# A change to a kernel

A Trainium2 kernel in raw Bass. Each change is traced through the code before it is run; then its result is given, and at the end why.

## The inputs

The reference program's inputs, by name, type and shape:

~~~text
x: float32 [8, 512, 256]
ctx_1024: float32 [8, 1024, 256]
mask_1x1xSxS2_bk1: bool [1, 1, 512, 1024]
L0_xattn_w_q: float32 [256, 1024]
L0_xattn_w_k: float32 [256, 1024]
L0_xattn_w_v: float32 [256, 1024]
L0_xattn_w_o: float32 [1024, 256]
L0_ffn_kernel: float32 [256, 256]
L0_ffn_bias: float32 [256]
L0_ffn_a: float32 [256, 16]
L0_ffn_b: float32 [16, 256]
~~~

## The kernel

This version passes the check below. Parts that the changes do not touch are left out, as marked.

~~~python
import concourse.bass as bass
from concourse import mybir
from contextlib import ExitStack
fp32 = mybir.dt.float32
fp16 = mybir.dt.float16
i32 = mybir.dt.int32
u8 = mybir.dt.uint8
ALU = mybir.AluOpType
ACT = mybir.ActivationFunctionType
AX = mybir.AxisListType
P = 128
EPS = 1e-5
QMAX = 7.0
ROUND = 1.5 * 2.0 ** 23
LOWEST = -3.0e38
MASKED = -1.0e30
WINDOW = 160
REST = WINDOW - P
GROUP = P // REST
WS = 64.0
def xattn_ffn(nc, x, ctx_in, mask, w_q, w_k, w_v, w_o, kern, bias, lora_a, lora_b, out):
    B, S, D = x.shape
    K = ctx_in.shape[1]
    HD = w_q.shape[1]
    DH = 64
    H = HD // DH
    R = lora_a.shape[1]
    ST, KT, DT, HT = S // P, K // P, D // P, HD // P
    NG = H // GROUP
    PV_BEHIND, HALF_BUFS, TURN_BUFS = 3, 3, 4
    SCALE = DH ** -0.5
    F_EXP = SCALE / (WS * WS)
# ... lines 33 to 40 left out
    with es:
        def sb(name, shape, dt=fp32):
            return es.enter_context(nc.sbuf_tensor(name, shape, dt))
        def sem(name):
            return es.enter_context(nc.semaphore(name))
# ... lines 46 to 63 left out
        ARENA = 186 * 1024
        arena = sb("arena", [P, ARENA // 4])
        class Layout:
            def __init__(self):
                self.at = 0
            def take(self, shape, dt=fp32):
                n = 1
                for s in shape:
                    n *= s
                words = n if dt in (fp32, i32) else n // 2
                a = arena[:, self.at:self.at + words]
                self.at += words
                assert self.at * 4 <= ARENA, self.at * 4
                if dt != fp32:
                    a = a.bitcast(dt)
                names = [f"a{i}" for i in range(len(shape))]
                if len(shape) == 1:
                    return a
                return a.rearrange(f"p ({' '.join(names)}) -> p {' '.join(names)}",
                                   **{m: s for m, s in zip(names[1:], shape[1:])})
        g = Layout()
        wq = g.take([DT, HD])
        wk = g.take([DT, HD])
# ... lines 87 to 113 left out
        g_y = g.take([2, D])
        f = Layout()
        f_q = [f.take([2, HT, S], fp16) for _ in range(2)]
        f_raw = Layout()
        f_raw.at = f.at // 4
        raw_q = f_raw.take([DT * HD])
        raw_k, raw_v = f_raw.take([DT * HD]), f_raw.take([DT * HD])
# ... lines 121 to 139 left out
        vs_lo = f.take([H, DH + 1], fp16)
        an = Layout()
        an.at = f.at
        mask_h = an.take([ST, K], fp16)
        key_no = an.take([K], fp16)
        key_left = an.take([K], fp16)
        key_end = an.take([K], fp16)
        scratch = an.take([K], fp16)
        probs = [f.take([GROUP, WINDOW]) for _ in range(2)]
        p_half = [f.take([3, GROUP, P], fp16) for _ in range(HALF_BUFS)]
        pT = [f.take([3, GROUP, P], fp16) for _ in range(TURN_BUFS)]
        neg_max = [f.take([GROUP]) for _ in range(2)]
        inv_sum = [f.take([GROUP]) for _ in range(2)]
        f_raw.at = f.at
        raw_w = [raw_q, raw_k, raw_v, f_raw.take([DT * HD])]
        attn = [f.take([HD]) for _ in range(2)]
        lora_at = Layout()
        lora_at.at = f.at
        lora = lora_at.take([DT, D])
        oT_hi = f.take([HT, P], fp16)
        oT_lo = f.take([HT, P], fp16)
        x1 = f.take([D])
        x1b = [f.take([D]) for _ in range(2)]
        x2 = f.take([D])
        x2T_hi = f.take([DT, P], fp16)
        x2T_lo = f.take([DT, P], fp16)
        spare = mask_u8.rearrange("p t k -> p (t k)").bitcast(fp32).rearrange("p (i d) -> p i d", d=D)
        x_res, y = spare[:, 0:2], spare[:, 2:4]
        ln_stats = f.take([ST, 6])
        ln_mv = f.take([ST, 2])
        ln_var = f.take([ST])
        ln_rstd = f.take([ST])
        ln_minus = f.take([ST])
        ln_shift = f.take([ST])
        t_stats = f.take([6])
        t_mv = f.take([2])
        t_var = f.take([1])
        t_minus = f.take([1])
        t_rstd = f.take([1])
        t_shift = f.take([1])
        MIXED, FIRST, END, START, T0, T1, T2, SLOT, HEAD = 0, 1, 2, 3, 4, 5, 6, 8, 10
        KEEP, REST_KEEP, REST_ROW, LEAD, SHORT = 11, 12, 13, 14, 15
        ps_a = es.enter_context(nc.psum_tensor("ps_a", [P, 2, 1024], fp32))
        gp_s = ps_a
        ps_b = [es.enter_context(nc.psum_tensor(f"ps_b{i}", [P, 512], fp32)) for i in range(4)]
        gp_t = ps_b[0:2]
        gp_o, gp_w = ps_b[2], ps_b[3]
        p_scores = [ps_a[:, i, :].rearrange("p (i n) -> p i n", i=2) for i in range(2)]
        p_max = [p_scores[i][:, 0, 2 * WINDOW:2 * WINDOW + GROUP] for i in range(2)]
        p_out = ps_b[0]
        p_lora, p_bias = ps_b[0], ps_a[:, 1, 512:1024]
        p_item = ps_b[1:4]
        p_max_row, p_max_all = ps_a[0:1, 1, 0:P], ps_a[:, 1, 256:257]
        ident_made = sem("ident_made")
        consts_made = sem("consts_made")
        w_loaded = sem("w_loaded")
# ... lines 196 to 210 left out
        lora_copied = sem("lora_copied")
# ... lines 212 to 215 left out
        ffn_made = sem("ffn_made")
# ... lines 217 to 244 left out
        split_hi = sem("split_hi")
        split_lo = [sem(f"split_lo{i}") for i in range(4)]
        scaled = sem("scaled")
        ffn_split = sem("ffn_split")
# ... lines 249 to 259 left out
        item_made = sem("item_made")
        item_hi = sem("item_hi")
        item_done = sem("item_done")
        scored = sem("scored")
        max_made = sem("max_made")
# ... lines 265 to 279 left out
        ITEMS = []
# ... lines 281 to 293 left out
        NI = len(ITEMS)
        assert NI % 2 == 0
        NU = ST * H
        TAIL = 5
        def item_evacuation(eng, kind, i, j, src, copy, scale_copy):
            if kind == "xT":
                return copy(g_xT[:, i, :], src[:, :])
            if kind == "cT":
                return copy(g_cT[:, i, j * 512:(j + 1) * 512], src[:, :])
            if kind == "q":
                return scale_copy(g_qT[:, i, :], src[:, :])
            if kind == "k":
                return copy(g_kT[:, i, j * 512:(j + 1) * 512], src[:, :])
            n = 512 // DH
            return copy(g_v[:, i, j * n:(j + 1) * n, 0:DH], src[:, :].rearrange("p (h d) -> p h d", h=n))
        NS = ST * NG
        NT = B * ST
        LAST = B * NS
        SLOTS = LAST + 3 * NG
        LANES = 3
        QUADS = B // GROUP
        PROJ = [["c", "x0"], [], ["x1"], ["k0", "k1"],
                ["k2", "k3"], [], ["q0"], ["q1"],
                ["q2", "q3"], [], ["q4"], ["q5"],
                ["q6", "q7"], [], ["v0"], ["v1"]]
        QUAD_ITEMS = {5: "h", 7: "r0", 11: "r1"}
        FIRST_PROJ = [["c", "x0"], ["x1"], ["k0", "k1"], ["k2"],
                      ["k3", "q0"], ["q1"], ["q2"], ["q3", "q4"],
                      ["q5"], [], ["q6"], ["q7", "v0"],
                      ["v1"], [], [], []]
        DEEP = 4
        LATE = [[("n", 3)], [("w", 2)], [("f", 3), ("o0", 1)], [("o1", 1)]]
        K_TILES = 2
        AHEAD = ["x0", "x1"] + [f"q{i}" for i in range(6)]
        ALL_PROJ = AHEAD + ["h", "c", "q6", "k0", "q7", "k1", "k2", "k3", "v0", "v1", "r0", "r1"]
        SPLIT = ("o0", "o1", "n")
        def slot_items(k):
            proj = list((FIRST_PROJ if k < NS else PROJ)[k % NS]) if k < LAST - NS else []
            if k % (NS * GROUP) // NS == 2 and k < LAST - GROUP * NS and k % NS in QUAD_ITEMS:
                proj.append(QUAD_ITEMS[k % NS])
            late = [(name, k // NG - back) for name, back in LATE[k % NG] if 0 <= k // NG - back < NT]
            return proj, late
        items_at, hi_at = [len(ALL_PROJ)], [len(ALL_PROJ)]
        for k in range(SLOTS):
            proj, late = slot_items(k)
            assert len(proj) + len(late) <= LANES
            items_at.append(items_at[k] + len(proj) + len(late))
            hi_at.append(hi_at[k] + len(proj) + sum(name in SPLIT for name, _ in late))
        class Slot:
            def __init__(self, k):
                self.k = k
                self.u, self.batch, self.par = k % NS, k // NS, k // NS % 2
                self.t, self.g = self.u // NG, self.u % NG
                self.proj, self.late = slot_items(k)
                self.norm_ahead = k < LAST - 2 * NS
            def before(self):
                return Slot(self.k - 1)
            def bank(self, i):
                return (items_at[self.k] + i) % LANES
            def item(self, i, more=0):
                return items_at[self.k] + i + more
            def hi_item(self, i, more=0):
                return hi_at[self.k] + i + more
        class Start:
            k, batch, par, proj = -1, -1, 1, ALL_PROJ
            def item(self, i, more=0):
                return i + more
            hi_item = item
            def bank(self, i):
                return i % LANES
        W_ORDER = (0, 1, 2, 3)
        def split_low(eng, i):
            eng.wait_ge(scaled, W_ORDER.index(i) + 1)
            eng.tensor_tensor(w_lo[i], raw_w[i], w_hi[i], ALU.subtract).then_inc(split_lo[i], 1)
        def split_query_low(eng, part):
            def cols(w):
                return w.rearrange("p (t n) -> p t n", t=DT)[:, :, part * HD // 2:(part + 1) * HD // 2]
            eng.wait_ge(scaled, 1)
            eng.tensor_tensor(cols(w_lo[0]), cols(raw_w[0]), cols(w_hi[0]), ALU.subtract).then_inc(split_lo[0], 1)
        def ffn_grid(dve):
            def link(ins, done):
                ins.then_inc(ffn_steps, 1)
                dve.wait_ge(ffn_steps, done)
            dve.wait_ge(ffn_max_all, 1)
            link(nc.vector.tensor_scalar(ffn_scale[:, 2:3], ffn_scale[:, 1:2], 1.0 / QMAX, None, ALU.mult), 1)
            link(nc.vector.reciprocal(ffn_scale[:, 3:4], ffn_scale[:, 2:3]), 2)
            link(nc.vector.tensor_scalar(ffn_t[:, :, :], ffn_w[:, :, :], ffn_scale[:, 3:4], ROUND, ALU.mult, ALU.add), 3)
        def ffn_weights(dve):
            def link(ins, done):
                ins.then_inc(ffn_steps, 1)
                dve.wait_ge(ffn_steps, done)
            link(nc.vector.tensor_scalar(ffn_w[:, :, :], ffn_t[:, :, :], ROUND, QMAX, ALU.subtract, ALU.min), 4)
            link(nc.vector.tensor_scalar(ffn_t[:, :, :], ffn_w[:, :, :], -8.0, ffn_scale[:, 2:3], ALU.max, ALU.mult), 5)
            dve.wait_ge(lora_copied, 1)
            nc.vector.tensor_tensor(ffn_w[:, :, :], ffn_t[:, :, :], lora, ALU.add).then_inc(ffn_made, 1)
        def rest_ready(batch):
            quad = batch // GROUP
            if quad == 0:
                return ALL_PROJ.index("h") + 1
            k = (quad * GROUP - 2) * NS + next(u for u in QUAD_ITEMS if QUAD_ITEMS[u] == "h")
            return items_at[k] + slot_items(k)[0].index("h") + 1
        def values_ready(batch):
            quad = batch // GROUP
            if quad == 0:
                return ALL_PROJ.index("r1") + 1
            k = (quad * GROUP - 2) * NS + next(u for u in QUAD_ITEMS if QUAD_ITEMS[u] == "r1")
            return items_at[k] + slot_items(k)[0].index("r1") + 1
        def fast_sp(sp):
            def turn_probs(k):
                sp.wait_ge(p_lo_made, k + 1)
                if k >= TURN_BUFS:
                    sp.wait_ge(pv_made, k - TURN_BUFS + 1)
                sp.dma_start_transpose(
                    pT[k % TURN_BUFS].rearrange("p i h q -> p (i h) q"),
                    p_half[k % HALF_BUFS].rearrange("p i h q -> p (i h q)")).then_inc(turned[k % TURN_BUFS], 16)
            def rest_values(batch):
                sp.wait_ge(item_done, values_ready(batch))
                if batch >= 2:
                    sp.wait_ge(pv_made, (batch - 1) * NS)
                rows = slice(REST * (batch % GROUP), REST * (batch % GROUP + 1))
                for i, src in enumerate((vs_hi, vs_lo, vs_hi)):
                    sp.dma_start(vr[batch % 2][REST * i:REST * (i + 1)], src[rows]).then_inc(vr_loaded[batch % 2], 16)
            def slot(s):
                if s.k < LAST:
                    turn_probs(s.k)
                if s.k == 0:
                    sp.wait_ge(keep_made, 1)
                    sp.wait_ge(zeros_made, 5)
                    rest_values(0)
                if s.u == 4 and s.batch + 1 < B:
                    rest_values(s.batch + 1)
                if s.u == (4 if s.batch == 0 else 1) and s.norm_ahead:
                    sp.wait_ge(xn_made, ST * (s.batch + 2))
                    sp.dma_start(x_in, x_v[s.batch + 2]).then_inc(x_loaded, 16)
                tile = s.k // NG - 1
                if s.g == 2 and 0 <= tile < NT:
                    if tile >= 2:
                        sp.wait_ge(t_var_made, tile - 1)
                    sp.dma_start(x_res[:, tile % 2], xt_v[tile]).then_inc(res_loaded[tile % 2], 16)
                tile = s.k // NG - 3
                if s.g == 3 and 0 <= tile:
                    sp.wait_ge(out_made, tile + 1)
                    sp.dma_start(outt_v[tile], y[:, tile % 2]).then_inc(out_stored[tile % 2], 16)
            for k in range(SLOTS):
                slot(Slot(k))
            for i in range(2):
                sp.wait_ge(out_stored[i], 16 * (NT // 2 + 1))
        def gather(b):
                nc.gpsimd.indirect_dma_start(
                    out=c_in[b % 2], out_offset=None, in_=ctx_rows,
                    in_offset=bass.IndirectOffsetOnAxis(ap=key_rows[:, b, 0:1], axis=0)) \
                    .then_inc(gathered[b % 2], 16)
        def gather_rest(quad):
                nc.gpsimd.indirect_dma_start(
                    out=c_rest, out_offset=None, in_=ctx_rows,
                    in_offset=bass.IndirectOffsetOnAxis(ap=key_rows[:, quad, 1:2], axis=0)) \
                    .then_inc(rest_gathered, 16)
        def fast_pool(pool):
            def norm(n):
                pool.wait_ge(ln_var_made, n)
                nc.gpsimd.tensor_tensor(ln_rstd, ln_var, neg_half[:, :], ALU.pow).then_inc(ln_pow_made, 1)
                pool.wait_ge(ln_pow_made, n - 1)
                nc.gpsimd.tensor_tensor(ln_shift, ln_minus, ln_rstd, ALU.mult).then_inc(ln_rstd_made, 1)
            def rest_parts(i):
                return p_half[i][:, 2].rearrange("p e (c k) -> p e c k", c=P // REST)
            def split_probs(k):
                pool.wait_ge(exp_made, k + 1)
                if k >= HALF_BUFS:
                    old = k - HALF_BUFS
                    pool.wait_ge(turned[old % TURN_BUFS], 16 * (old // TURN_BUFS + 1))
                main, rest = probs[k % 2][:, :, 0:P], probs[k % 2][:, :, P:WINDOW]
                hi_main, lo_main = p_half[k % HALF_BUFS][:, 0], p_half[k % HALF_BUFS][:, 1]
                rests = rest_parts(k % HALF_BUFS)
                nc.gpsimd.tensor_copy(hi_main, main).then_inc(p_hi_made, 1)
                nc.gpsimd.tensor_copy(rests[:, :, 0:2, :], rest.unsqueeze(2).broadcast_to([P, GROUP, 2, REST])) \
                    .then_inc(p_hi_made, 1)
                pool.wait_ge(p_hi_made, 2 * k + 1)
                nc.gpsimd.tensor_tensor(lo_main, main, hi_main, ALU.subtract)
                pool.wait_ge(p_hi_made, 2 * k + 2)
                nc.gpsimd.tensor_tensor(rests[:, :, 2, :], rest, rests[:, :, 0, :], ALU.subtract).then_inc(p_lo_made, 1)
            gather(1)
            for i in range(HALF_BUFS):
                nc.gpsimd.memset(rest_parts(i)[:, :, 3, :], 0.0)
            split_low(nc.gpsimd, 3)
            norm(2)
            def slot(s):
                if s.k < LAST - 1:
                    split_probs(s.k)
                if s.k == LAST - 2:
                    split_probs(LAST - 1)
                tile = s.k // NG - 2
                if s.g == 2 and 0 <= tile < NT:
                    pool.wait_ge(t_var_made, tile + 1)
                    nc.gpsimd.tensor_tensor(t_rstd, t_var, neg_half[:, 0:1], ALU.pow).then_inc(t_pow_made, 1)
                    pool.wait_ge(t_pow_made, tile + 1)
                    nc.gpsimd.tensor_tensor(t_shift, t_minus, t_rstd, ALU.mult).then_inc(t_rstd_made, 1)
                    nc.gpsimd.tensor_tensor(x1b[tile % 2], x1, bias_all[:, :], ALU.add).then_inc(x1b_made, 1)
                if s.u == 1 and s.norm_ahead:
                    pool.wait_ge(item_made, ALL_PROJ.index("c") + 1 if s.batch == 0 else items_at[s.k - 1 - NS] + 1)
                    gather(s.batch + 2)
                if s.u == 2 and s.batch % GROUP == 1 and s.batch < B - GROUP:
                    pool.wait_ge(item_made, rest_ready(s.batch))
                    gather_rest(s.batch // GROUP + 1)
                if s.u == 11 and s.norm_ahead:
                    norm(s.batch + 3)
            for k in range(SLOTS):
                slot(Slot(k))
        def high(act, i):
            act.wait_ge(raw_loaded[i], 16)
            nc.scalar.activation(w_hi[i], raw_w[i], ACT.Copy, scale=WS).then_inc(split_hi, 1)
        def rescale(act, i):
            act.wait_ge(split_hi, W_ORDER.index(i) + 1)
            nc.scalar.activation(raw_w[i], raw_w[i], ACT.Copy, scale=WS).then_inc(scaled, 1)
        def fast_act(act):
            def item(s, i, name):
                par = 1 - s.par
                kind, j = name[0], int(name[1:] or 0)
                act.wait_ge(item_made, s.item(i, 1))
                bank = p_item[s.bank(i)]
                if kind == "c":
                    own = slice(REST * ((s.batch + 1) % GROUP), REST * ((s.batch + 1) % GROUP + 1))
                    ins = nc.scalar.activation(cT_hi[:, :, 0:P], bank[:, 0:D].rearrange("p (d k) -> p d k", d=DT),
                                               ACT.Copy)
                    act.wait_ge(item_done, rest_ready(s.batch + 1))
                    nc.scalar.activation(cT_hi[:, :, P:WINDOW], rT_hi[:, :, own], ACT.Copy)
                    ins = nc.scalar.activation(cT_lo[:, :, P:WINDOW], rT_lo[:, :, own], ACT.Copy)
                elif kind == "h":
                    ins = nc.scalar.activation(rT_hi, bank[:, 0:D].rearrange("p (d k) -> p d k", d=DT), ACT.Copy)
                elif kind == "x":
                    ins = nc.scalar.activation(xT_hi[:, j, :], bank[:, :], ACT.Copy)
                elif kind == "k":
                    a, z = K_TILES * j, K_TILES * (j + 1)
                    ins = nc.scalar.activation(
                        f_k[par][:, 0, a:z, :],
                        bank[:, 0:(z - a) * WINDOW].rearrange("p (m k) -> p m k", m=z - a), ACT.Copy)
                elif kind == "v":
                    n = H // 2
                    ins = nc.scalar.activation(v_hi[par][:, n * j:n * (j + 1), 0:DH],
                                               bank[:, :].rearrange("p (h d) -> p h d", h=n), ACT.Copy,
                                               scale=span[:, KEEP:KEEP + 1])
                elif kind == "r":
                    n = H // 2
                    if s.k >= 0:
                        for i in range(2):
                            act.wait_ge(vr_loaded[i], 16 * 3 * ((s.batch + 2) // 2))
                    ins = nc.scalar.activation(vs_hi[:, n * j:n * (j + 1), 0:DH],
                                               bank[:, :].rearrange("p (h d) -> p h d", h=n), ACT.Copy,
                                               scale=span[:, REST_KEEP:REST_KEEP + 1])
                else:
                    ins = nc.scalar.activation(f_q[par][:, 0, j, :], bank[:, :], ACT.Copy)
                ins.then_inc(item_hi, 1)
            def exps(k):
                act.wait_ge(max_made, k + 1)
                if k >= 2:
                    act.wait_ge(p_lo_made, k - 1)
                for h in range(GROUP):
                    ins = nc.scalar.activation(probs[k % 2][:, h, :],
                                               p_scores[k % 2][:, h % 2, h // 2 * WINDOW:(h // 2 + 1) * WINDOW],
                                               ACT.Exp, bias=neg_max[k % 2][:, h:h + 1], scale=F_EXP)
                ins.then_inc(exp_made, 1)
            def norm_apply(t, n):
                act.wait_ge(ln_rstd_made, n)
                nc.scalar.activation(xn[:, t, :], x_in[:, t, :], ACT.Identity, bias=ln_shift[:, t:t + 1],
                                     scale=ln_rstd[:, t:t + 1]).then_inc(xn_made, 1)
            def tail_item(s, i, name):
                act.wait_ge(item_made, s.item(i, 1))
                bank = p_item[s.bank(i)]
                if name == "n":
                    ins = nc.scalar.activation(x2T_hi.rearrange("p t q -> p (t q)"), bank[:, 0:D], ACT.Copy)
                else:
                    m = slice(HT // 2 * int(name[1]), HT // 2 * (int(name[1]) + 1))
                    ins = nc.scalar.activation(oT_hi[:, m, :].rearrange("p t q -> p (t q)"), bank[:, :], ACT.Copy)
                ins.then_inc(item_hi, 1)
            s = Start()
            for i, name in enumerate(ALL_PROJ):
                if i < len(AHEAD):
                    continue
                item(s, i, name)
                if name == "k0":
                    act.wait_ge(rows_made, 2)
                    for par in range(2):
                        nc.scalar.activation(v_hi[par][:, :, DH], ones_h[:, 0:H], ACT.Copy, scale=span[:, KEEP:KEEP + 1])
                    nc.scalar.activation(vs_hi[:, :, DH], ones_h[:, 0:H], ACT.Copy,
                                         scale=span[:, REST_KEEP:REST_KEEP + 1]).then_inc(keep_made, 1)
                if name == "k1":
                    exps(0)
                if name == "k3":
                    exps(1)
                if name in ("v1", "r1"):
                    half = int(name == "r1")
                    for t in range(ST // 2 * half, ST // 2 * (half + 1)):
                        norm_apply(t, 2)
                    exps(2 + half)
            def slot(s):
                for name, tile in s.late:
                    if name == "n":
                        act.wait_ge(t_rstd_made, tile + 1)
                        nc.scalar.activation(x2, x1, ACT.Identity, bias=t_shift[:, :], scale=t_rstd[:, :]) \
                            .then_inc(x2_made, 1)
                if DEEP - 1 <= s.k < LAST - 1:
                    exps(s.k + 1)
                if s.k == 4:
                    act.wait_ge(ffn_made, 1)
                    nc.scalar.activation(f_ffn_hi, ffn_w[:, :, :], ACT.Copy).then_inc(split_hi, 1)
                for i, name in enumerate(s.proj):
                    item(s, i, name)
                for i, (name, _) in enumerate(s.late):
                    if name in SPLIT:
                        tail_item(s, len(s.proj) + i, name)
                if s.norm_ahead and s.u >= NS - ST:
                    norm_apply(s.u - (NS - ST), s.batch + 3)
            for k in range(SLOTS):
                slot(Slot(k))
        def fast_dve(dve):
            links = [0]
            def link(ins):
                links[0] += 1
                ins.then_inc(f_chain, 1)
                dve.wait_ge(f_chain, links[0])
# ... lines 613 to 615 left out
            def norm_stats(t, n):
                dve.wait_ge(x_loaded, n)
                ins = nc.vector.bn_stats(ln_stats[:, t, :], x_in[:, t, :])
                if t == ST - 1:
                    link(ins)
            def norm_var():
                nc.vector.memset(wait_slot[:, :], 0.0)
                for t in range(ST):
                    ins = nc.vector.bn_aggr(ln_mv[:, t, :], ln_stats[:, t, :])
                link(ins)
                nc.vector.tensor_scalar(ln_minus, ln_mv[:, :, 0], -1.0, None, ALU.mult)
                nc.vector.tensor_scalar(ln_var, ln_mv[:, :, 1], EPS, None, ALU.add).then_inc(ln_var_made, 1)
            def item(s, i, name):
                par = 1 - s.par
                kind, j = name[0], int(name[1:] or 0)
                dve.wait_ge(item_hi, s.hi_item(i, 1))
                bank = p_item[s.bank(i)]
                if kind == "c":
                    ins = nc.vector.tensor_tensor(cT_lo[:, :, 0:P], bank[:, 0:D].rearrange("p (d k) -> p d k", d=DT),
                                                  cT_hi[:, :, 0:P], ALU.subtract)
                elif kind == "h":
                    ins = nc.vector.tensor_tensor(rT_lo, bank[:, 0:D].rearrange("p (d k) -> p d k", d=DT), rT_hi,
                                                  ALU.subtract)
                elif kind == "x":
                    ins = nc.vector.tensor_tensor(xT_lo[:, j, :], bank[:, :], xT_hi[:, j, :], ALU.subtract)
                elif kind == "k":
                    a, z = K_TILES * j, K_TILES * (j + 1)
                    ins = nc.vector.tensor_tensor(
                        f_k[par][:, 1, a:z, :],
                        bank[:, 0:(z - a) * WINDOW].rearrange("p (m k) -> p m k", m=z - a),
                        f_k[par][:, 0, a:z, :], ALU.subtract)
                elif kind == "v":
                    n = H // 2
                    ins = nc.vector.scalar_tensor_tensor(
                        out=v_lo[par][:, n * j:n * (j + 1), 0:DH], in0=bank[:, :].rearrange("p (h d) -> p h d", h=n),
                        scalar=span[:, KEEP:KEEP + 1], in1=v_hi[par][:, n * j:n * (j + 1), 0:DH], op0=ALU.mult,
                        op1=ALU.subtract)
                elif kind == "r":
                    n = H // 2
                    ins = nc.vector.scalar_tensor_tensor(
                        out=vs_lo[:, n * j:n * (j + 1), 0:DH], in0=bank[:, :].rearrange("p (h d) -> p h d", h=n),
                        scalar=span[:, REST_KEEP:REST_KEEP + 1], in1=vs_hi[:, n * j:n * (j + 1), 0:DH], op0=ALU.mult,
                        op1=ALU.subtract)
                else:
                    ins = nc.vector.tensor_tensor(f_q[par][:, 1, j, :], bank[:, :], f_q[par][:, 0, j, :],
                                                  ALU.subtract)
                ins.then_inc(item_done, 1)
            def maxima(k):
                dve.wait_ge(scored, k + 1)
                link(nc.vector.tensor_reduce(
                    p_max[k % 2].rearrange("p (i e) -> p e i", e=2),
                    p_scores[k % 2][:, :, 0:2 * WINDOW].rearrange("p e (i k) -> p e i k", i=2), AX.X, ALU.max,
                    negate=True))
                nc.vector.tensor_scalar(neg_max[k % 2], p_max[k % 2], F_EXP, None, ALU.mult).then_inc(max_made, 1)
            for i, name in enumerate(ALL_PROJ):
                if i < len(AHEAD) - 2:
                    continue
                item(start, i, name)
                if name == "k1":
                    maxima(0)
                if name == "k2":
                    maxima(1)
                if name == "v0":
                    maxima(2)
                if name == "r0":
                    maxima(3)
                if name == "c":
                    for t in range(ST):
                        norm_stats(t, 32)
                if name == "k0":
                    norm_var()
            def tail_item(s, i, name, tile):
                bank = p_item[s.bank(i)]
                if name in SPLIT:
                    split_before = sum(other in SPLIT for other, _ in s.late[:i - len(s.proj)])
                    dve.wait_ge(item_hi, s.hi_item(len(s.proj) + split_before, 1))
                else:
                    dve.wait_ge(item_made, s.item(i, 1))
                if name[0] == "o":
                    m = slice(HT // 2 * int(name[1]), HT // 2 * (int(name[1]) + 1))
                    nc.vector.tensor_tensor(oT_lo[:, m, :].rearrange("p t q -> p (t q)"), bank[:, :],
                                            oT_hi[:, m, :].rearrange("p t q -> p (t q)"), ALU.subtract) \
                        .then_inc(item_done, 1)
                elif name == "n":
                    nc.vector.tensor_tensor(x2T_lo.rearrange("p t q -> p (t q)"), bank[:, 0:D],
                                            x2T_hi.rearrange("p t q -> p (t q)"), ALU.subtract).then_inc(item_done, 1)
                elif name == "w":
                    dve.wait_ge(res_loaded[tile % 2], 16 * (tile // 2 + 1))
                    if tile >= 1:
                        dve.wait_ge(x1b_made, tile)
                    nc.vector.scalar_tensor_tensor(out=x1, in0=bank[:, 0:D], scalar=1.0 / (WS * WS),
                                                   in1=x_res[:, tile % 2], op0=ALU.mult, op1=ALU.add) \
                        .then_inc(item_done, 1)
                    dve.wait_ge(item_done, s.item(i, 1))
                    link(nc.vector.bn_stats(t_stats, x1))
                    nc.vector.memset(wait_slot[:, :], 0.0)
                    link(nc.vector.bn_aggr(t_mv, t_stats))
                    nc.vector.tensor_scalar(t_minus, t_mv[:, 0:1], -1.0, None, ALU.mult)
                    nc.vector.tensor_scalar(t_var, t_mv[:, 1:2], EPS, None, ALU.add).then_inc(t_var_made, 1)
                else:
                    dve.wait_ge(x1b_made, tile + 1)
                    dve.wait_ge(out_stored[tile % 2], 16 * (tile // 2 + 1))
                    nc.vector.tensor_tensor(y[:, tile % 2], bank[:, 0:D], x1b[tile % 2], ALU.add).then_inc(out_made, 1)
                    dve.wait_ge(out_made, tile + 1)
                    dve.sem_inc(item_done, 1)
            def slot(s):
                k = s.k - PV_BEHIND - 1
                if 0 <= k < LAST:
                    out_bank = p_out[:, 0:GROUP * (DH + 1)].rearrange("p (h d) -> p h d", h=GROUP)
                    dve.wait_ge(pv_made, k + 1)
                    link(nc.vector.reciprocal(inv_sum[k % 2], out_bank[:, :, DH]))
                    nc.vector.tensor_tensor(
                        attn[k // NG % 2][:, k % NG * GROUP * DH:(k % NG + 1) * GROUP * DH]
                        .rearrange("p (h d) -> p h d", h=GROUP),
                        out_bank[:, :, 0:DH], inv_sum[k % 2].unsqueeze(2).broadcast_to([P, GROUP, DH]), ALU.mult) \
                        .then_inc(attn_made, 1)
                b = s.before() if s.k >= 1 else None
                first = 1
                if b:
                    for i, name in enumerate(b.proj[:first]):
                        item(b, i, name)
                if DEEP - 1 <= s.k < LAST - 1:
                    maxima(s.k + 1)
                if s.k == 1:
                    ffn_grid(dve)
                if s.k == 3:
                    ffn_weights(dve)
                if s.k == 5:
                    dve.wait_ge(split_hi, 5)
                    nc.vector.tensor_tensor(f_ffn_lo, ffn_w[:, :, :], f_ffn_hi, ALU.subtract).then_inc(ffn_split, 1)
                if b:
                    for i, name in enumerate(b.proj[first:]):
                        item(b, first + i, name)
                    for i, (name, tile) in enumerate(b.late):
                        tail_item(b, len(b.proj) + i, name, tile)
                if s.norm_ahead and s.u in (9, 10):
                    for t in range(ST // 2 * (s.u - 9), ST // 2 * (s.u - 8)):
                        norm_stats(t, 16 * (s.batch + 3))
                if s.norm_ahead and s.u == 11:
                    norm_var()
            for k in range(SLOTS):
                slot(Slot(k))
        def fast_pe(pe):
            def wt(i, half):
                return (w_hi, w_lo)[half][i].rearrange("p (t n) -> p t n", t=HT if i == 3 else DT)
            def halves(dst, terms, first=True, last=True):
                n = 3 * len(terms)
                for j, (a_hi, a_lo, b_hi, b_lo) in enumerate(terms):
                    for i, (a, c) in enumerate(((a_hi, b_hi), (a_hi, b_lo), (a_lo, b_hi))):
                        at = 3 * j + i
                        mm = nc.tensor.matmul(dst, a, c, start=(first and at == 0), stop=(last and at == n - 1))
                return mm
            def claim(s, i):
                if s.k >= 0 or i >= LANES:
                    pe.wait_ge(item_done, s.item(i, 1 - LANES))
                return p_item[s.bank(i)]
            def item(s, i, name):
                kind, j = name[0], int(name[1:] or 0)
                bank = claim(s, i)
                if kind == "c":
                    b = s.batch + 1
                    pe.wait_ge(gathered[b % 2], 16 * (b // 2 + 1))
                    for d in range(DT):
                        mm = nc.tensor.transpose(bank[:, d * P:(d + 1) * P], c_in[b % 2][:, d * P:(d + 1) * P],
                                                 ident[:, :])
                elif kind == "h":
                    pe.wait_ge(rest_gathered, 16 * ((s.batch + 2) // GROUP + 1))
                    for d in range(DT):
                        mm = nc.tensor.transpose(bank[:, d * P:(d + 1) * P], c_rest[:, d * P:(d + 1) * P], ident[:, :])
                elif kind == "x":
                    pe.wait_ge(xn_made, ST * (s.batch + 2))
                    for t in range(ST):
                        mm = nc.tensor.transpose(bank[:, t * P:(t + 1) * P], xn[:, t, j * P:(j + 1) * P], ident[:, :])
                elif kind == "k":
                    a, z = K_TILES * j, K_TILES * (j + 1)
                    for m in range(a, z):
                        cols = slice(m * P, (m + 1) * P)
                        mm = halves(bank[:, (m - a) * WINDOW:(m - a + 1) * WINDOW],
                                    [(wt(1, 0)[:, d, cols], wt(1, 1)[:, d, cols], cT_hi[:, d, :],
                                      cT_lo[:, d, :]) for d in range(DT)])
                elif kind == "q":
                    cols = slice(j * P, (j + 1) * P)
                    mm = halves(bank[:, :], [(wt(0, 0)[:, d, cols], wt(0, 1)[:, d, cols], xT_hi[:, d, :],
                                              xT_lo[:, d, :]) for d in range(DT)])
                else:
                    high, low = (cT_hi, cT_lo) if kind == "v" else (rT_hi, rT_lo)
                    cols = slice(j * 512, (j + 1) * 512)
                    mm = halves(bank[:, :], [(high[:, d, 0:P], low[:, d, 0:P], wt(2, 0)[:, d, cols],
                                              wt(2, 1)[:, d, cols]) for d in range(DT)])
                mm.then_inc(item_made, 1)
            def queries_done(batch, grp):
                last = f"q{2 * grp + 1}"
                if batch == 0:
                    return max(ALL_PROJ.index(last), ALL_PROJ.index(f"k{grp}")) + 1
                k = next(k for k in range((batch - 1) * NS, batch * NS) if last in slot_items(k)[0])
                return Slot(k).item(slot_items(k)[0].index(last), 1)
            def scores(k):
                par, t, grp = k // NS % 2, k % NS // NG, k % NG
                if t == 0:
                    pe.wait_ge(item_done, queries_done(k // NS, grp))
                if k >= 2:
                    pe.wait_ge(exp_made, k - 1)
                elif k == 1:
                    pe.wait_ge(bias_copied, 1)
                    pe.wait_ge(ffn_max_all, 1)
                for i in range(2):
                    m = 2 * grp + i
                    for q_half, k_half in ((0, 0), (0, 1), (1, 0)):
                        for e in range(2):
                            own = slice(e * DH, (e + 1) * DH)
                            mm = nc.tensor.matmul(p_scores[k % 2][:, e, i * WINDOW:(i + 1) * WINDOW],
                                                  f_q[par][own, q_half, m, t * P:(t + 1) * P],
                                                  f_k[par][own, k_half, m, :],
                                                  start=(q_half + k_half == 0), stop=(q_half == 1))
                mm.then_inc(scored, 1)
            def weighted_values(k):
                par, grp = k // NS % 2, k % NG
                pe.wait_ge(turned[k % TURN_BUFS], 16 * (k // TURN_BUFS + 1))
                if k == 0:
                    pe.wait_ge(lora_copied, 1)
                if k % NS == 0:
                    pe.wait_ge(vr_loaded[par], 16 * 3 * (k // NS // 2 + 1))
                if k >= 1:
                    pe.wait_ge(attn_made, k)
                turn, cols = pT[k % TURN_BUFS], DH + 1
                for e in range(GROUP):
                    h, dst = grp * GROUP + e, p_out[:, e * cols:(e + 1) * cols]
                    halves(dst, [(turn[:, 0, e, :], turn[:, 1, e, :], v_hi[par][:, h, :], v_lo[par][:, h, :])],
                           last=False)
                    mm = nc.tensor.matmul(dst, turn[:, 2, e, :], vr[par][:, h, :], start=False, stop=True)
                mm.then_inc(pv_made, 1)
            start = Start()
            for i, name in enumerate(ALL_PROJ):
                if i < len(AHEAD):
                    continue
                if name in ("k0", "v0"):
                    pe.wait_ge(split_lo[{"k0": 1, "v0": 2}[name]], 1)
                if name == "k0":
                    pe.wait_ge(item_done, ALL_PROJ.index("c") + 1)
                item(start, i, name)
                if name == "k1":
                    scores(0)
                if name == "k2":
                    scores(1)
                if name == "v0":
                    scores(2)
                if name == "r0":
                    scores(3)
            pe.wait_ge(keep_made, 1)
            pe.wait_ge(zeros_made, 5)
            def tail_item(s, i, name, tile):
                bank = claim(s, i)
                if name[0] == "o":
                    pe.wait_ge(attn_made, NG * tile + (2 if name == "o0" else 4))
                    for m in range(HT // 2):
                        c = int(name[1]) * HT // 2 + m
                        mm = nc.tensor.transpose(bank[:, m * P:(m + 1) * P],
                                                 attn[tile % 2][:, c * P:(c + 1) * P], ident[:, :])
                elif name == "w":
                    if tile == 0:
                        pe.wait_ge(split_lo[3], 1)
                    pe.wait_ge(item_done, items_at[s.k - 1])
                    mm = halves(bank[:, 0:D], [(oT_hi[:, m, :], oT_lo[:, m, :], wt(3, 0)[:, m, :],
                                                wt(3, 1)[:, m, :]) for m in range(HT)])
                elif name == "n":
                    pe.wait_ge(x2_made, tile + 1)
                    for d in range(DT):
                        mm = nc.tensor.transpose(bank[:, d * P:(d + 1) * P], x2[:, d * P:(d + 1) * P], ident[:, :])
                else:
                    if tile == 0:
                        pe.wait_ge(ffn_split, 1)
                    pe.wait_ge(item_done, items_at[s.k - 1])
                    mm = halves(bank[:, 0:D], [(x2T_hi[:, d, :], x2T_lo[:, d, :], f_ffn_hi[:, d, :],
                                                f_ffn_lo[:, d, :]) for d in range(DT)])
                mm.then_inc(item_made, 1)
            def slot(s):
                if DEEP - 2 <= s.k < LAST - 2:
                    scores(s.k + 2)
                if 0 <= s.k - PV_BEHIND < LAST:
                    weighted_values(s.k - PV_BEHIND)
                for i, name in enumerate(s.proj):
                    item(s, i, name)
                for i, (name, tile) in enumerate(s.late):
                    tail_item(s, len(s.proj) + i, name, tile)
            for k in range(SLOTS):
                slot(Slot(k))
        def after_setup(eng):
            for i in range(4):
                eng.wait_ge(raw_loaded[i], 16)
            eng.wait_ge(x_loaded, 32)
            eng.wait_ge(scaled, 3)
            eng.wait_ge(split_lo[0], 2)
            eng.wait_ge(split_lo[1], 1)
            eng.wait_ge(split_lo[2], 1)
            eng.wait_ge(zeros_made, 5)
            eng.wait_ge(gathered[0], 16)
            eng.wait_ge(rest_gathered, 16)
            eng.wait_ge(item_hi, len(AHEAD))
            eng.wait_ge(lora_copied, 1)
            eng.wait_ge(bias_copied, 1)
# ... lines 916 to 961 left out
        def general_dve(dve):
# ... lines 963 to 974 left out
            LINKS = ST + 1 + NU + ST * 2
# ... lines 976 to 978 left out
                def link(ins, apart=False):
                    chain[0] += 1
                    ins.then_inc(g_dve, 1)
                    dve.wait_ge(g_dve, base + chain[0])
                    if apart:
                        nc.vector.memset(wait_slot[:, :], 0.0)
# ... lines 985 to 1054 left out
        def general_pe(pe):
# ... lines 1056 to 1065 left out
            with pe.Fori(0, B) as b:
                for n, (kind, i, j) in enumerate(ITEMS):
                    dst = gp_t[n % 2]
                    pe.wait_ge(g_item_dve if n % 2 == 0 else g_item_act, b * (NI // 2) + (n // 2 + 1))
                    if kind == "xT":
                        for t in range(ST):
# ... lines 1072 to 1096 left out
                pe.wait_ge(g_item_act, b * (NI // 2) + (NI // 2 + 1))
                def scores(u):
                    t, h = u // H, u % H
                    lo = DH * (h % 2)
                    for c in range(K // 512):
                        mm = nc.tensor.matmul(gp_s[:, u % 2, c * 512:(c + 1) * 512],
                                              g_qT[lo:lo + DH, h // 2, t * P:(t + 1) * P],
                                              g_kT[lo:lo + DH, h // 2, c * 512:(c + 1) * 512], start=True, stop=True)
                    mm.then_inc(g_scores, 1)
# ... lines 1106 to 1152 left out
        def path(eng, fast, general):
            eng.wait_ge(setup_done, 1)
            with eng.If(eng.value_load(flag[0:1, 0:1], min_val=0, max_val=1)):
                fast(eng)
            with eng.Else():
                general(eng)
# ... lines 1159 to 1205 left out
        def _(act):
# ... lines 1207 to 1213 left out
            def query_high(j):
                i = ALL_PROJ.index(f"q{j}")
                act.wait_ge(item_made, i + 1)
                nc.scalar.activation(f_q[0][:, 0, j, :], p_item[i % LANES][:, :], ACT.Copy).then_inc(item_hi, 1)
# ... lines 1218 to 1229 left out
            high(act, 2)
            act.wait_ge(split_lo[0], 1)
            query_high(0)
            rescale(act, 2)
# ... lines 1234 to 1240 left out
            act.wait_ge(lora_made, 1)
            nc.scalar.activation(lora.rearrange("p t n -> p (t n)"), p_lora[:, :], ACT.Copy).then_inc(lora_copied, 1)
            query_high(4)
            query_high(5)
            path(act, fast_act, general_act)
        @block.vector
        def _(dve):
            steps = [0]
            def link(ins):
                steps[0] += 1
                ins.then_inc(setup_dve, 1)
                dve.wait_ge(setup_dve, steps[0])
# ... lines 1253 to 1263 left out
            def col(i):
                return span[:, i:i + 1]
# ... lines 1266 to 1278 left out
            def query_low(j):
                i = ALL_PROJ.index(f"q{j}")
                dve.wait_ge(item_hi, i + 1)
                nc.vector.tensor_tensor(f_q[0][:, 1, j, :], p_item[i % LANES][:, :], f_q[0][:, 0, j, :],
                                        ALU.subtract).then_inc(item_done, 1)
            def row_numbers(j):
                link(nc.vector.scalar_tensor_tensor(out=scratch, in0=key_no, scalar=col(SLOT + j), in1=ps_a[:, 0, :],
# ... lines 1286 to 1298 left out
            for j in range(DT):
                dve.wait_ge(item_hi, j + 1)
                nc.vector.tensor_tensor(xT_lo[:, j, :], p_item[j][:, :], xT_hi[:, j, :], ALU.subtract) \
                    .then_inc(item_done, 1)
            row_numbers(0)
            nc.vector.tensor_scalar(key_rows[:, :, 0], batch_row[:, :, 0], col(T1), None, ALU.add).then_inc(rows_made, 1)
            link(nc.vector.tensor_scalar(key_left, ps_a[:, 0, :], S - 0.5, None, ALU.is_lt))
            link(nc.vector.tensor_scalar(col(SHORT), col(LEAD), float(K) - 0.5, None, ALU.is_lt))
            dve.wait_ge(split_lo[0], 2)
            query_low(0)
            row_numbers(1)
# ... lines 1310 to 1330 left out
        def _(pe):
# ... lines 1332 to 1356 left out
            def query(j):
                i = ALL_PROJ.index(f"q{j}")
                if i >= LANES:
                    pe.wait_ge(item_done, max(i + 1 - LANES, DT))
                pe.wait_ge(split_lo[0], 1 + j // (HT // 2))
                cols = slice(j * P, (j + 1) * P)
                for d in range(DT):
# ... lines 1364 to 1366 left out
                mm.then_inc(item_made, 1)
            pe.wait_ge(item_done, DT)
            query(0)
            pe.wait_ge(ffn_max_part, 1)
# ... lines 1371 to 1377 left out
_INS = ['x', 'ctx_1024', 'mask_1x1xSxS2_bk1', 'L0_xattn_w_q', 'L0_xattn_w_k', 'L0_xattn_w_v', 'L0_xattn_w_o',
        'L0_ffn_kernel', 'L0_ffn_bias', 'L0_ffn_a', 'L0_ffn_b']
_OUTS = [((8, 512, 256), 'float32')]
def kernel(**inputs):
# ... lines 1382 to 1387 left out
    for name in _INS:
        a = _np.ascontiguousarray(inputs[name])
        arrays[f"in_{name}_dram"] = a
        args.append(nc.dram_tensor(f"in_{name}_dram", a.shape, _mybir.dt.from_np(a.dtype), kind="ExternalInput").ap())
    for i, (shape, dtype) in enumerate(_OUTS):
        dt = _mybir.dt.from_np(_np.dtype(dtype))
        args.append(nc.dram_tensor(f"out_{i}_dram", shape, dt, kind="ExternalOutput").ap())
# ... lines 1395 to 1399 left out
~~~

## The check

Each version is built for the chip and then run in the instruction-level simulator with its race detector on. The run must end, and the outputs must be finite and agree with the reference within bounds. A version can fail by a data race, a semaphore race, a deadlock, NaN or inf, wrong values, a read of memory that it has not written, or a refusal by the build. The simulator fills memory that was never written with NaN and refuses most reads of bytes that still belong to an earlier tile.

## Change 1, to the kernel above

~~~diff
--- before.py
+++ after.py
@@ -317,15 +317,17 @@
                 ["q2", "q3"], [], ["q4"], ["q5"],
                 ["q6", "q7"], [], ["v0"], ["v1"]]
         QUAD_ITEMS = {5: "h", 7: "r0", 11: "r1"}
-        FIRST_PROJ = [["c", "x0"], ["x1"], ["k0", "k1"], ["k2"],
-                      ["k3", "q0"], ["q1"], ["q2"], ["q3", "q4"],
-                      ["q5"], [], ["q6"], ["q7", "v0"],
-                      ["v1"], [], [], []]
+        FIRST_PROJ = [["c"], ["k0", "k1"], ["k2", "k3"], ["x0", "x1"],
+                      ["q0"], ["q1"], ["q2"], ["q3"],
+                      ["q4", "q5"], [], ["q6"], ["q7"],
+                      ["v0"], ["v1"], [], []]
         DEEP = 4
         LATE = [[("n", 3)], [("w", 2)], [("f", 3), ("o0", 1)], [("o1", 1)]]
         K_TILES = 2
         AHEAD = ["x0", "x1"] + [f"q{i}" for i in range(6)]
-        ALL_PROJ = AHEAD + ["h", "c", "q6", "k0", "q7", "k1", "k2", "k3", "v0", "v1", "r0", "r1"]
+        ALL_PROJ = AHEAD + ["h", "c", "k0", "q6", "k1", "q7", "k2", "k3", "r0", "r1", "v0", "v1"]
+        SCORES_BEHIND = {"q6": 0, "q7": 1, "k3": 2, "v0": 3}
+        NORM_SLOT = 0
         SPLIT = ("o0", "o1", "n")
         def slot_items(k):
             proj = list((FIRST_PROJ if k < NS else PROJ)[k % NS]) if k < LAST - NS else []
@@ -398,6 +400,9 @@
                 return ALL_PROJ.index("r1") + 1
             k = (quad * GROUP - 2) * NS + next(u for u in QUAD_ITEMS if QUAD_ITEMS[u] == "r1")
             return items_at[k] + slot_items(k)[0].index("r1") + 1
+        def first_item(name):
+            k = next(k for k in range(NS) if name in FIRST_PROJ[k])
+            return items_at[k] + FIRST_PROJ[k].index(name) + 1
         def fast_sp(sp):
             def turn_probs(k):
                 sp.wait_ge(p_lo_made, k + 1)
@@ -475,10 +480,11 @@
             for i in range(HALF_BUFS):
                 nc.gpsimd.memset(rest_parts(i)[:, :, 3, :], 0.0)
             split_low(nc.gpsimd, 3)
-            norm(2)
             def slot(s):
                 if s.k < LAST - 1:
                     split_probs(s.k)
+                if s.k == NORM_SLOT:
+                    norm(2)
                 if s.k == LAST - 2:
                     split_probs(LAST - 1)
                 tile = s.k // NG - 2
@@ -579,11 +585,14 @@
                     exps(0)
                 if name == "k3":
                     exps(1)
-                if name in ("v1", "r1"):
-                    half = int(name == "r1")
-                    for t in range(ST // 2 * half, ST // 2 * (half + 1)):
+                if name == "r1":
+                    exps(2)
+                if name == "v1":
+                    for t in range(ST // 2):
                         norm_apply(t, 2)
-                    exps(2 + half)
+                    exps(3)
+                    for t in range(ST // 2, ST):
+                        norm_apply(t, 2)
             def slot(s):
                 for name, tile in s.late:
                     if name == "n":
@@ -592,7 +601,7 @@
                             .then_inc(x2_made, 1)
                 if DEEP - 1 <= s.k < LAST - 1:
                     exps(s.k + 1)
-                if s.k == 4:
+                if s.k == 9:
                     act.wait_ge(ffn_made, 1)
                     nc.scalar.activation(f_ffn_hi, ffn_w[:, :, :], ACT.Copy).then_inc(split_hi, 1)
                 for i, name in enumerate(s.proj):
@@ -671,18 +680,12 @@
                 if i < len(AHEAD) - 2:
                     continue
                 item(start, i, name)
-                if name == "k1":
-                    maxima(0)
-                if name == "k2":
-                    maxima(1)
-                if name == "v0":
-                    maxima(2)
-                if name == "r0":
-                    maxima(3)
-                if name == "c":
+                if name in SCORES_BEHIND:
+                    maxima(SCORES_BEHIND[name])
+                if name == "q7":
                     for t in range(ST):
                         norm_stats(t, 32)
-                if name == "k0":
+                if name == "k2":
                     norm_var()
             def tail_item(s, i, name, tile):
                 bank = p_item[s.bank(i)]
@@ -736,11 +739,11 @@
                         item(b, i, name)
                 if DEEP - 1 <= s.k < LAST - 1:
                     maxima(s.k + 1)
-                if s.k == 1:
+                if s.k == 6:
                     ffn_grid(dve)
-                if s.k == 3:
+                if s.k == 8:
                     ffn_weights(dve)
-                if s.k == 5:
+                if s.k == 10:
                     dve.wait_ge(split_hi, 5)
                     nc.vector.tensor_tensor(f_ffn_lo, ffn_w[:, :, :], f_ffn_hi, ALU.subtract).then_inc(ffn_split, 1)
                 if b:
@@ -848,19 +851,13 @@
             for i, name in enumerate(ALL_PROJ):
                 if i < len(AHEAD):
                     continue
-                if name in ("k0", "v0"):
-                    pe.wait_ge(split_lo[{"k0": 1, "v0": 2}[name]], 1)
+                if name in ("k0", "r0"):
+                    pe.wait_ge(split_lo[{"k0": 1, "r0": 2}[name]], 1)
                 if name == "k0":
                     pe.wait_ge(item_done, ALL_PROJ.index("c") + 1)
                 item(start, i, name)
-                if name == "k1":
-                    scores(0)
-                if name == "k2":
-                    scores(1)
-                if name == "v0":
-                    scores(2)
-                if name == "r0":
-                    scores(3)
+                if name in SCORES_BEHIND:
+                    scores(SCORES_BEHIND[name])
             pe.wait_ge(keep_made, 1)
             pe.wait_ge(zeros_made, 5)
             def tail_item(s, i, name, tile):
@@ -894,6 +891,8 @@
                 if 0 <= s.k - PV_BEHIND < LAST:
                     weighted_values(s.k - PV_BEHIND)
                 for i, name in enumerate(s.proj):
+                    if s.k < NS and name in ("k0", "q0"):
+                        pe.wait_ge(item_done, first_item("c" if name == "k0" else "x1"))
                     item(s, i, name)
                 for i, (name, tile) in enumerate(s.late):
                     tail_item(s, len(s.proj) + i, name, tile)
~~~

### Trace

1. Hunks in order.
- `FIRST_PROJ`: new placement of batch 1's projections in slots 0 to 13. Touches banks `p_item`, `cT_*`, `xT_*`, `f_k[1]`, `f_q[1]`, `v_*[1]`.
- `ALL_PROJ`: new start order. `SCORES_BEHIND` and `NORM_SLOT` added.
- `first_item`: count of `item_done` for a slot item.
- Pool: `norm(2)` moves to slot 0, after `split_probs(0)`.
- ACT start: `exps(2)` after r1; `exps(3)` between two halves of `norm_apply`.
- ACT slot: `f_ffn_hi` copy moves from slot 4 to slot 9.
- DVE start: maxima, norm_stats and norm_var moved.
- DVE slots: `ffn_grid` 1 to 6, `ffn_weights` 3 to 8, `f_ffn_lo` 5 to 10.
- PE start: the split_lo wait for v0 becomes one for r0; scores moved.
- PE slots: added `item_done` waits before k0 and q0.

2. Constants: q0 to q7 give HT=8, HD=1024, H=16. REST=32, GROUP=4, NG=4, ST=4, DT=2, NS=16, B=8, NT=32, LAST=128, SLOTS=140. Lane limit: slot 8 has q4 and q5 with no late item (n would be tile -1). Slot 10 has q6 and o0, slot 12 v0 and n, slot 13 v1 and w. None exceeds 3, so the assertion holds.

3. Start indices: x0=0, x1=1, q0..q5=2..7, h=8, c=9, k0=10, q6=11, k1=12, q7=13, k2=14, k3=15, r0=16, r1=17, v0=18, v1=19. Does each score find its operands? scores(0), after q6, waits for `item_done` 11 (k0). scores(1), after q7, waits for 13 (k1). scores(2), after k3, waits for 15 (k2). scores(3), after v0, waits for 16 (k3). All those items precede on PE. r0 now reads `w_lo[2]` first, and `split_lo[2]` is waited there; v0 follows on PE. Closed.

4. Could the start deadlock? exps(0) after k1 needs maxima(0), placed after q6 on DVE. exps(1) after k3 needs maxima(1), after q7. scores(3) needs `exp_made` 2, which ACT gives after k3. exps(2) needs `p_lo_made` 1; Pool's `split_probs(0)` precedes `norm(2)`. The norm needs `ln_var_made` 2, produced on DVE after k2. The first `norm_apply` needs the rstd from Pool slot 0. exps(3) needs `p_lo_made` 2 from Pool slot 1, whose `exp_made` 2 is available. No cycle appears.

5. Batch 1 in the slots: c=20, k0=21, k1=22, k2=23, k3=24, x0=25, x1=26, q0=27. k0's claim waits only for 19, but `first_item("c")` is 21, so `cT_hi` and `cT_lo` are complete. q0's claim waits for 25, and `first_item("x1")` is 27. v0 and v1 read `cT` in slots 12 and 13, before c in slot 16. The last old `cT` readers, v0 and v1 of the start, precede c on PE, and ACT waits on `item_made`. Closed by the two added waits.

6. x path: `norm_apply(t, 2)` brings `xn_made` to 8; PE's x0 in slot 3 waits for 4*(0+2)=8. SP reloads `x_in` only after the same 8. Pool's norm(3) is in slot 11, after norm(2). Fine.

7. Now the ffn moves. What do those reads share memory with? `lora_at.at = f.at; lora = lora_at.take([DT, D])` takes 2*256 fp32 = 512 words at `f.at`, without advancing `f`. The next line, `oT_hi = f.take([HT, P], fp16)`, takes 8*128/2 = 512 words at the same place. So `lora` and `oT_hi` are the same bytes: tiles m 0..3 cover words 0..255, and m 4..7 cover words 256..511.

8. Who writes `oT_hi` first? `LATE[2]` has ("o0", 1) and `LATE[3]` has ("o1", 1), so tile 0 comes in slots 6 and 7. ACT's `tail_item` writes m 0..3 in slot 6 and m 4..7 in slot 7. It waits only for `item_made`. Before the change ACT waited for `ffn_made` in slot 4, ahead of both writes, and that wait protected lora. It is now at `s.k == 9`, after both.

9. The reader is DVE in slot 8: `nc.vector.tensor_tensor(ffn_w[:, :, :], ffn_t[:, :, :], lora, ALU.add)`, behind `lora_copied` only. First half: DVE in slot 7 handles slot 6's o0 and waits on its `item_hi`, so ACT's write surely precedes the read. The lora product in words 0..255 is already replaced by fp16 attention halves read as fp32. This gives wrong weights on every schedule.

10. Second half: is o1's write in ACT slot 7 ordered with the read? DVE slot 8 runs attn(4) behind `pv_made` 5, item q3 behind q3's `item_hi`, maxima(9) behind `scored` 10, then `ffn_weights`. Slot 7's o1 is waited for only afterwards, in the `b.late` loop. ACT slot 7 runs exps(8), q3, then o1. q3's `item_hi` comes before o1's write, so it does not cover it. `pv_made` 5 comes from PE slot 7's weighted_values(4), ahead of its items. `scored` 10 comes from scores(9) in PE slot 7, behind `exp_made` 8, which ACT gives in slot 6. Nothing orders the write before the read.

11. Is the write ordered after the read instead? PE's o1 needs `attn_made` 4, given by DVE in slot 7 (k=3), and its claim needs an `item_done` two items back, at most slot 6 work. Neither follows the slot 8 read. ACT reaches `ffn_made` only in slot 9. Hence ACT's write of words 256..511 and DVE's read of them are unordered both ways: a data race in SBUF. The engines are independent processors, synchronised only through semaphores, as the Trainium skill's architecture overview states.

12. Remaining: `ffn_split` comes from DVE slot 10, and PE's first f is in slot 14, so no hang. `split_hi` 5 comes from ACT slot 9, after `ffn_made` from DVE slot 8, so there is no cycle. The placement of `ffn_w`, `ffn_t` and `f_ffn_hi` is in left-out lines, and the finding does not need it. The fast path is taken only by a flag computed in left-out lines, but this pipeline is the evident case.

13. Ranking: the overwritten first half corrupts values on every schedule. The unordered access of the second half exists in the order relation on every schedule and is met in slots 7 to 8, during the run with the detector on. The forecast is a data race on the lora/oT_hi bytes; wrong values are the alternative if the detector misses it.

Verdict before the run: it fails with a data race (chance of passing: 4 in 100).

### Result

The version failed with a data race.

~~~text
RaceCondition: Single-core race (core 0)
READ(arena) without proper synchronization with prior op WRITE(arena) which is Activation instruction #98, but this READ is only synchronized with Activation instructions through #97.
Prior Instruction I-2252 : ACT Activation wait:S[item_made]>=33 out=[dt.float16@arena_set+74016:[[95232, 128], [1, 512]]] in=[dt.float32@ps_b3_set:[[512, 128], [1, 512]], 0, 1, 0] func=ActivationFunctionType.Copy  update:S[item_hi]++1
Current Instruction I-4342 : DVE TensorTensor wait:S[lora_copied]>=1 out=[dt.float32@ffn_w_set:[[512, 128], [1, 512]]] in=[dt.float32@ffn_t_set:[[512, 128], [1, 512]], dt.float32@arena_set+36752:[[47616, 128], [1, 512]]] op=AluOpType.add  update:S[ffn_made]++1
~~~

## Trying a fix

Steps 7, 10 and 11 found this fault: I-2252 is ACT's o1 write to oT_hi tiles 4 to 7 behind item_made 33, and I-4342 is DVE's slot 8 read of lora behind lora_copied, synchronised only through Activation #97, with the write at #98.

~~~diff
--- before.py
+++ after.py
@@ -602,5 +602,5 @@
                 if DEEP - 1 <= s.k < LAST - 1:
                     exps(s.k + 1)
-                if s.k == 9:
+                if s.k == 6:
                     act.wait_ge(ffn_made, 1)
                     nc.scalar.activation(f_ffn_hi, ffn_w[:, :, :], ACT.Copy).then_inc(split_hi, 1)
@@ -742,5 +742,5 @@
                 if s.k == 6:
                     ffn_grid(dve)
-                if s.k == 8:
+                if s.k == 6:
                     ffn_weights(dve)
                 if s.k == 10:
~~~

DVE now reads lora in slot 6, and ACT waits for ffn_made there before o0 first writes oT_hi. DVE gives max_made 8 before ffn_weights, so exps(7) and the new wait close no cycle. In slot 6 ffn_grid still precedes ffn_weights, and the split_hi count stays 5. The remaining risk is a second fault in the reordered start or an alias in left-out lines. The start counts traced all hold, including item_done 21 before weighted_values(0), so a pass is likely. Chance of passing: 88 in 100.

The patched version passed the check.

The pass confirms that with `ffn_weights` and ACT's `ffn_made` wait both in slot 6, `lora` is read before `oT_hi` is written; the patched version was not run on a chip. The patch cures the fault. It gives up the change's slots 8 and 9 for these two steps and puts `ffn_grid` and `ffn_weights` into one DVE slot. Moving `ffn_grid` to slot 5 would part them again; that was not run.

## Why change 1 failed

The rule is from the code: bytes that two tensors share may be written for the second only after the last read of the first, by a semaphore where another engine writes. The Trainium skill's overview adds that engines are ordered only by semaphores. Before the change, ACT's `ffn_made` wait in slot 4 stood ahead of both `oT_hi` writes.

A chip would be harmed: o0's half is overwritten before the read on every schedule, so the FFN weights are wrong (not run).

The trace in hindsight. Steps 7 to 11 decided it: the shared 512 words, the wait moved past slots 6 and 7, and the missing order for `o1`. The message settles the doubt of step 13, whether the detector or the values would speak first, and confirms that the fast path ran. "Two items back" in step 11 is loose: `o1` is item 32 and its claim waits for `item_done` 30, which is item 29, slot 6's q2, three items back. Step 12 left the places of `ffn_w`, `ffn_t` and `f_ffn_hi` and the source of the flag to unprinted lines. The certain overwrite of step 9 is ordered behind `o0`'s `item_hi`, so it is no race and has no line in the message; its wrong values were not run.

To carry over. When a schedule change moves a wait or a last read later, or a first write earlier, list every buffer that is laid over the bytes read, and check that its first write is still ordered after that read, here by a semaphore.
